# When the Vector engine prepares the gate and output biases for the recurrent scan

A Trainium2 kernel in raw Bass, reviewed for correctness before it was run.

## The reference

~~~python
import numpy as np
import jax
import jax.numpy as jnp
def _softmax(x, axis=-1):
    return jax.nn.softmax(x, axis=axis)
def _gelu(x):
    return jax.nn.gelu(x, approximate=True)
def _silu(x):
    return jax.nn.silu(x)
def _sigmoid(x):
    return jax.nn.sigmoid(x)
def _layernorm(x, axis=-1, eps=1e-05):
    m = jnp.mean(x, axis=axis, keepdims=True)
    v = jnp.var(x, axis=axis, keepdims=True)
    return (x - m) / jnp.sqrt(v + eps)
def _scatter_add(tgt, idx, src, axis=0):
    return tgt.at[idx].add(src)
def _segment_sum(src, seg, n):
    return jax.ops.segment_sum(src, seg, n)
kernel_name = 'mk_lm_tower_d1_tok_ids512_r4_2b10d1'
def setup_inputs(seed: int=0):
    np.random.seed(seed)
    _w = jnp.asarray
    def _rec_inputs():
        import jax
        import jax.numpy as jnp
        _rk = jax.random.key(seed)
        x = jax.random.randint(jax.random.fold_in(_rk, 1), (32, 512), 0, 12564, jnp.int32)
        return x
    x = _rec_inputs()
    def _L0_tok_setup():
        import jax, jax.numpy as jnp
        import numpy as np
        VOCAB, D, B, S, E = (50257, 128, 8, 512, 5)
        L_CONST = 1000000000.0
        key = jax.random.key(seed)
        k = jax.random.split(key, 5)
        return {'input_ids': jax.random.randint(k[0], (B, S), 0, VOCAB, dtype=jnp.int64), 'emb_table': jax.random.normal(k[1], (VOCAB, D), dtype=jnp.float32), 'gate_table': jax.random.uniform(k[2], (VOCAB, 1), dtype=jnp.float32, minval=0.001, maxval=1.0), 'expert_w': jax.random.normal(k[3], (E, D, D), dtype=jnp.float32) * 0.02, 'expert_b': jax.random.normal(k[4], (E, D), dtype=jnp.float32) * 0.02}
    _L0_tok_all = _L0_tok_setup()
    _L0_tok_in = {k: v for k, v in _L0_tok_all.items() if k in ('emb_table', 'gate_table', 'expert_w', 'expert_b')}
    del _L0_tok_all
    def _L0_attn_setup():
        import jax, jax.numpy as jnp
        import numpy as np
        B, S, D = (8, 512, 128)
        key = jax.random.key(seed)
        k1, k2 = jax.random.split(key)
        lstm_out = jax.random.normal(k1, (B, S, D), dtype=jnp.float32)
        limit = float(np.sqrt(6.0 / (D + D)))
        attention_weights = jax.random.uniform(k2, (D, D), dtype=jnp.float32, minval=-limit, maxval=limit)
        return {'lstm_out': lstm_out, 'attention_weights': attention_weights}
    _L0_attn_all = _L0_attn_setup()
    _L0_attn_in = {k: v for k, v in _L0_attn_all.items() if k in ('attention_weights',)}
    del _L0_attn_all
    def _L0_ffn_setup():
        import jax, jax.numpy as jnp
        import numpy as np
        B, T, D, H = (64, 128, 128, 256)
        def _linear_params(key, out_dim, in_dim):
            kw, kb = jax.random.split(key)
            bound = 1.0 / np.sqrt(in_dim)
            W = jax.random.uniform(kw, (out_dim, in_dim), jnp.float32, -bound, bound)
            b = jax.random.uniform(kb, (out_dim,), jnp.float32, -bound, bound)
            return (W, b)
        key = jax.random.key(seed)
        ks = jax.random.split(key, 8)
        x = jax.random.normal(ks[0], (B, T, D), jnp.float32)
        Wuz, buz = _linear_params(ks[1], H, D)
        Wwz, bwz = _linear_params(ks[2], H, H)
        Wur, bur = _linear_params(ks[3], H, D)
        Wwr, bwr = _linear_params(ks[4], H, H)
        Wu, bu = _linear_params(ks[5], H, D)
        Ww, bw = _linear_params(ks[6], H, H)
        Wo, bo = _linear_params(ks[7], D, H)
        return dict(x=x, Wuz=Wuz, buz=buz, Wwz=Wwz, bwz=bwz, Wur=Wur, bur=bur, Wwr=Wwr, bwr=bwr, Wu=Wu, bu=bu, Ww=Ww, bw=bw, Wo=Wo, bo=bo)
    _L0_ffn_all = _L0_ffn_setup()
    _L0_ffn_in = {k: v for k, v in _L0_ffn_all.items() if k in ('Wuz', 'buz', 'Wwz', 'bwz', 'Wur', 'bur', 'Wwr', 'bwr', 'Wu', 'bu', 'Ww', 'bw', 'Wo', 'bo')}
    del _L0_ffn_all
    return {'x': x, 'L0_tok_emb_table': _L0_tok_in['emb_table'], 'L0_tok_gate_table': _L0_tok_in['gate_table'], 'L0_tok_expert_w': _L0_tok_in['expert_w'], 'L0_tok_expert_b': _L0_tok_in['expert_b'], 'L0_attn_attention_weights': _L0_attn_in['attention_weights'], 'L0_ffn_Wuz': _L0_ffn_in['Wuz'], 'L0_ffn_buz': _L0_ffn_in['buz'], 'L0_ffn_Wwz': _L0_ffn_in['Wwz'], 'L0_ffn_bwz': _L0_ffn_in['bwz'], 'L0_ffn_Wur': _L0_ffn_in['Wur'], 'L0_ffn_bur': _L0_ffn_in['bur'], 'L0_ffn_Wwr': _L0_ffn_in['Wwr'], 'L0_ffn_bwr': _L0_ffn_in['bwr'], 'L0_ffn_Wu': _L0_ffn_in['Wu'], 'L0_ffn_bu': _L0_ffn_in['bu'], 'L0_ffn_Ww': _L0_ffn_in['Ww'], 'L0_ffn_bw': _L0_ffn_in['bw'], 'L0_ffn_Wo': _L0_ffn_in['Wo'], 'L0_ffn_bo': _L0_ffn_in['bo']}
def reference(x, L0_tok_emb_table, L0_tok_gate_table, L0_tok_expert_w, L0_tok_expert_b, L0_attn_attention_weights, L0_ffn_Wuz, L0_ffn_buz, L0_ffn_Wwz, L0_ffn_bwz, L0_ffn_Wur, L0_ffn_bur, L0_ffn_Wwr, L0_ffn_bwr, L0_ffn_Wu, L0_ffn_bu, L0_ffn_Ww, L0_ffn_bw, L0_ffn_Wo, L0_ffn_bo):
    import jax
    import jax.numpy as jnp
    def _L0_tok_ref(input_ids, emb_table, gate_table, expert_w, expert_b):
        import jax, jax.numpy as jnp
        import numpy as np
        VOCAB, D, B, S, E = (50257, 128, 8, 512, 5)
        L_CONST = 1000000000.0
        d = emb_table.shape[1]
        n_exp = expert_w.shape[0]
        data = emb_table[input_ids]
        gate = gate_table[input_ids] * d
        idx_arr = jnp.arange(d, dtype=gate.dtype)
        frac = (L_CONST * gate - jnp.floor(L_CONST * gate)) / L_CONST
        mask = (idx_arr[None, None, :] < gate).astype(gate.dtype) + frac
        divisor = float(d // n_exp)
        eidx = jnp.clip(jnp.floor_divide(mask.sum(-1), divisor).astype(jnp.int32), 0, n_exp - 1)
        xm = data * mask
        y_all = jnp.einsum('bsd,eod->bseo', xm, expert_w) + expert_b[None, None]
        onehot = jax.nn.one_hot(eidx, n_exp, dtype=xm.dtype)
        return jnp.einsum('bseo,bse->bso', y_all, onehot)
    def _L0_attn_ref(lstm_out, attention_weights):
        import jax, jax.numpy as jnp
        import numpy as np
        B, S, D = (8, 512, 128)
        proj = jnp.einsum('bsd,de->bse', lstm_out, attention_weights)
        scores = jnp.tanh(jnp.einsum('bsd,btd->bst', proj, lstm_out))
        attn = jax.nn.softmax(scores, axis=-1)
        return jnp.einsum('bst,btd->bsd', attn, lstm_out)
    def _L0_ffn_ref(x, Wuz, buz, Wwz, bwz, Wur, bur, Wwr, bwr, Wu, bu, Ww, bw, Wo, bo):
        import jax, jax.numpy as jnp
        import numpy as np
        B, T, D, H = (64, 128, 128, 256)
        def _linear_params(key, out_dim, in_dim):
            kw, kb = jax.random.split(key)
            bound = 1.0 / np.sqrt(in_dim)
            W = jax.random.uniform(kw, (out_dim, in_dim), jnp.float32, -bound, bound)
            b = jax.random.uniform(kb, (out_dim,), jnp.float32, -bound, bound)
            return (W, b)
        b_, t_, _ = x.shape
        h_dim = Wwz.shape[0]
        xz = (jnp.einsum('btd,hd->bth', x, Wuz) + buz).transpose(1, 0, 2)
        xr = (jnp.einsum('btd,hd->bth', x, Wur) + bur).transpose(1, 0, 2)
        xc = (jnp.einsum('btd,hd->bth', x, Wu) + bu).transpose(1, 0, 2)
        def step(h, inp):
            xz_t, xr_t, xc_t = inp
            z = jax.nn.sigmoid(xz_t + h @ Wwz.T + bwz)
            r = jax.nn.sigmoid(xr_t + h @ Wwr.T + bwr)
            c = jnp.tanh(xc_t + h * r @ Ww.T + bw)
            h_new = z * h + (1.0 - z) * c
            return (h_new, h_new)
        h0 = jnp.zeros((b_, h_dim), x.dtype)
        _, hs = jax.lax.scan(step, h0, (xz, xr, xc))
        out = jax.nn.sigmoid(jnp.einsum('tbh,dh->btd', hs, Wo) + bo)
        return out
    h = _L0_tok_ref(x, L0_tok_emb_table, L0_tok_gate_table, L0_tok_expert_w, L0_tok_expert_b)
    h = h + _L0_attn_ref(_layernorm(h, axis=-1), L0_attn_attention_weights)
    h = h + _L0_ffn_ref(_layernorm(h, axis=-1), L0_ffn_Wuz, L0_ffn_buz, L0_ffn_Wwz, L0_ffn_bwz, L0_ffn_Wur, L0_ffn_bur, L0_ffn_Wwr, L0_ffn_bwr, L0_ffn_Wu, L0_ffn_bu, L0_ffn_Ww, L0_ffn_bw, L0_ffn_Wo, L0_ffn_bo)
    return h
_drawn_inputs = setup_inputs
def setup_inputs(seed=0):
    import zlib
    import numpy as np
    out = dict(_drawn_inputs(seed))
    spreads = {}
    factors = {'L0_ffn_Wuz': 3.051,
     'L0_ffn_buz': 27.833,
     'L0_ffn_Wwz': 8.0,
     'L0_ffn_bwz': 36.981,
     'L0_ffn_Wur': 8.0,
     'L0_ffn_bur': 43.791,
     'L0_ffn_Wwr': 8.0,
     'L0_ffn_bwr': 62.123,
     'L0_ffn_bu': 5.876,
     'L0_ffn_Ww': 2.924,
     'L0_ffn_bw': 7.62,
     'L0_ffn_bo': 3.236}
    for name, (base, spread) in spreads.items():
        noise = np.random.default_rng([zlib.crc32(name.encode()), seed]).standard_normal(out[name].shape)
        drawn = base * np.exp(spread * noise) if base else spread * noise
        out[name] = jnp.asarray(drawn.astype(out[name].dtype))
    for name, factor in factors.items():
        out[name] = (out[name] * factor).astype(out[name].dtype)
    return out
~~~

## The kernel before

This version passed the check below.

~~~python
from contextlib import ExitStack
import concourse.bass as bass
from concourse import mybir
F32 = mybir.dt.float32
F16 = mybir.dt.float16
BF16 = mybir.dt.bfloat16
I32 = mybir.dt.int32
U32 = mybir.dt.uint32
ALU = mybir.AluOpType
ACT = mybir.ActivationFunctionType
AX_X = mybir.AxisListType.X
RMAX = bass.bass_isa.ReduceOp.max
P = 128
B, S, D, H, E = 32, 512, 128, 256, 5
T = S // P
ROW = D + 1
KC = H // P
GS = 4
GC = GS * B
BODY = 2 * GS
BIG = float(2 ** 23)
L_CONST = 1e9
EXPERT_SPAN = D // E
EXPERT_FROM = [float(EXPERT_SPAN * e - 1) for e in range(E)]
EPS = 1e-5
SMALLEST_SCALE = 2.0 ** -12
EXPONENT_BITS = 0x7F800000
def tower_kernel(nc, x_cols, table, expert_wT, expert_b, attn_w, wxT, bx, bh, whT, woT, bo, consts, out):
    h2_dram = nc.dram_tensor("residual_scratch", (B, S, D), F32, kind="Internal").ap()
    with ExitStack() as ctx:
        def sb(name, shape, dt=F32):
            return ctx.enter_context(nc.sbuf_tensor(name, shape, dt))
        def sem(name):
            return ctx.enter_context(nc.semaphore(name))
        bank = [ctx.enter_context(nc.psum_tensor(f"bank{i}", [P, 512], F32)) for i in range(8)]
        const = sb("const", [P, 2 * P + 7])
        ident, unit = const[:, 0:P], const[:, P:2 * P]
        row_from = const[:, 2 * P:2 * P + 1]
        exp_part = [const[:, 2 * P + 1 + i:2 * P + 2 + i] for i in range(3)]
        one_part = [const[:, 2 * P + 4 + i:2 * P + 5 + i] for i in range(3)]
        ones16 = sb("ones16", [P, P], BF16)
        token_id = sb("token_id", [P, B * T], I32)
        w_expert = sb("w_expert", [P, E, D])
        w_expert_in = sb("w_expert_in", [P, E, D])
        w_attn = sb("w_attn", [P, D])
        w_x = sb("w_x", [P, 3, H])
        w_h_in = sb("w_h_in", [P, 3, KC, H])
        w_h = sb("w_h", [P, 2, 3, KC, H], F16)
        w_o_in = sb("w_o_in", [P, KC, D])
        w_o = sb("w_o", [P, KC, D])
        NBIAS = 3 * H + 2 * D
        bias_in = sb("bias_in", [P, NBIAS])
        bias_less = sb("bias_less", [P, NBIAS])
        bias_rest = sb("bias_rest", [P, 3, NBIAS])
        bias_part = sb("bias_part", [P, 3, NBIAS], BF16)
        bias_sum = sb("bias_sum", [P, 3, NBIAS], BF16)
        bias_x, bias_o = bias_sum[:, 2, 0:3 * H], bias_sum[:, 2, 3 * H:3 * H + D]
        bias_e = bias_sum[:, 2, 3 * H + D:NBIAS]
        scales = sb("scales", [P, 8])
        w_max, w_min, w_abs, w_all, w_clamp, h_scale, h_scale2, w_scale = (scales[:, i:i + 1] for i in range(8))
        neg_h_scale = sb("neg_h_scale", [P, 1])
        ids_now = sb("ids_now", [P, 2, T], I32)
        emb = sb("emb", [P, 2, T, ROW])
        gate = sb("gate", [P, 2, T])
        frac = sb("frac", [P, 2, T])
        gwork = sb("gwork", [P, 8, T])
        mask = sb("mask", [P, T, P])
        xm = sb("xm", [P, T, P])
        xmT = sb("xmT", [P, T * P])
        kept = sb("kept", [P, E - 1, T * P])
        bias_row = sb("bias_row", [P, T * P], BF16)
        h1 = sb("h1", [P, 2, T, P])
        stat1, stat2 = sb("stat1", [P, T, 6]), sb("stat2", [P, T, 6])
        mv1, mv2 = sb("mv1", [P, T, 2]), sb("mv2", [P, T, 2])
        var1, var2 = sb("var1", [P, T]), sb("var2", [P, T])
        rstd1, rstd2 = sb("rstd1", [P, T]), sb("rstd2", [P, T])
        minus_half = sb("minus_half", [P, T])
        xn = sb("xn", [P, 2, T, ROW])
        xnT = sb("xnT", [P, T * P])
        projT = sb("projT", [P, T * P])
        th = sb("th", [P, T, T * P])
        ex = sb("ex", [P, T, T * P])
        rsum = sb("rsum", [P, T])
        h2 = sb("h2", [P, 2, T, P])
        xf = sb("xf", [P, T, P])
        scan_x = sb("scan_x", [P, (S + GS) * B])
        h32 = sb("h32", [P, KC, BODY * B])
        h_a, h_b = sb("h_a", [P, KC, B], F16), sb("h_b", [P, KC, B], F16)
        r, z, c = sb("r", [P, KC, B]), sb("z", [P, KC, B]), sb("c", [P, KC, B])
        rh, rh_a, rh_b = sb("rh", [P, KC, B]), sb("rh_a", [P, KC, B], F16), sb("rh_b", [P, KC, B], F16)
        zh, zh_a, zh_b = sb("zh", [P, KC, B]), sb("zh_a", [P, KC, B], F16), sb("zh_b", [P, KC, B], F16)
        omz = sb("omz", [P, KC, B])
        u, u_a, u_b = sb("u", [P, KC, B]), sb("u_a", [P, KC, B], F16), sb("u_b", [P, KC, B], F16)
        res = sb("res", [P, 2, D])
        sig = sb("sig", [P, 2, D])
        fin = sb("fin", [P, 2, D])
        s_ids, s_in, s_wh = sem("s_ids"), sem("s_in"), sem("s_wh")
        s_bias_e, s_bias = sem("s_bias_e"), sem("s_bias")
        s_zero, s_dve, s_pool0 = sem("s_zero"), sem("s_dve"), sem("s_pool0")
        s_front, s_max, s_scan = sem("s_front"), sem("s_max"), sem("s_scan")
        front = {n: sem("f_" + n) for n in (
            "ids", "gate0", "gate", "mask", "xm", "xm_t", "gate_t", "xmT", "kept", "bias_row", "y", "h1", "bn1",
            "mv1", "var1", "rstd1", "xn", "xn_t", "xnT", "proj", "projT", "att", "rsum", "h2", "bn2", "mv2", "var2",
            "rstd2", "xf", "xf_t", "scan_x")}
        f_emb = [sem(f"f_emb{i}") for i in range(2)]
        f_store = [sem(f"f_store{i}") for i in range(2)]
        f_score = [sem(f"f_score{t}") for t in range(T)]
        f_tanh = [sem(f"f_tanh{t}") for t in range(T)]
        f_exp = [sem(f"f_exp{t}") for t in range(T)]
        g = {n: sem("g_" + n) for n in (
            "r_pre", "z_pre", "c_pre", "r", "z", "c", "rh", "rh_a", "rh_b", "zh", "zh_a", "zh_b", "omz",
            "u", "u_a", "u_b", "h", "h_a", "h_b", "o_pre", "o_sig", "o_fin")}
        o_res = [sem(f"o_res{i}") for i in range(2)]
        o_store = [sem(f"o_store{i}") for i in range(2)]
        tT, gT, sc, y_bank, o_bank, misc = bank[0], bank[1], bank[2:4], bank[4], bank[5:7], bank[7]
        pre_r = [bank[i][:, 0:KC * GC].rearrange("p (m n) -> p m n", m=KC) for i in (0, 1)]
        pre_z = [bank[i][:, 0:KC * GC].rearrange("p (m n) -> p m n", m=KC) for i in (2, 3)]
        pre_c = [bank[i][:, 0:KC * GC].rearrange("p (m n) -> p m n", m=KC) for i in (4, 5)]
        pre_o = [bank[i][:, 0:D] for i in (6, 7)]
        def rows(eng, base):
            if isinstance(base, int):
                return lambda k: base + k
            cache = {}
            def at(k):
                if k not in cache:
                    cache[k] = eng.snap(base + k)
                return cache[k]
            return at
        def wait(eng, s, value):
            if not (isinstance(value, int) and value <= 0):
                eng.wait_ge(s, value)
        def wait_apart(eng, s, value, constants, count):
            if not isinstance(value, int):
                value = eng.to_reg(value)
            eng.wait_ge(constants, count)
            wait(eng, s, value)
        def landed(eng, i, at):
            base = at(0)
            if isinstance(base, int):
                return 16 * T * (base // 2 + 1)
            return eng.snap((base - i % 2) * (8 * T) + 16 * T)
        def gate_steps(eng, at, per_row, k):
            base = at(0)
            return base * per_row + k if isinstance(base, int) else eng.snap(base * per_row + k)
        def stored(eng, i, at):
            base = at(0)
            if isinstance(base, int):
                return 16 * (base // 2)
            return eng.snap((base - i % 2) * 8)
        def front_schedule(eng, stages, scan_constants={}):
            for i in range(-3, 4):
                stages(i, rows(eng, i))
            with eng.Fori(2, B // 2 - 2) as n:
                for p in range(2):
                    at = rows(eng, eng.snap(n * 2 + p))
                    stages(4 + p, at)
            for i in range(B - 4, B + 1):
                stages(i, rows(eng, i))
                if i in scan_constants:
                    scan_constants[i]()
        def is_row(i):
            return 0 <= i < B
        def scan_schedule(eng, body):
            for n in range(2):
                body(rows(eng, n * BODY), rows(eng, n * 2), rows(eng, n * 16), n == 0)
            with eng.Fori(2, S // BODY) as n:
                body(rows(eng, eng.snap(n * BODY)), rows(eng, eng.snap(n * 2)), rows(eng, eng.snap(n * 16)), False)
        block = ctx.enter_context(nc.Block())
        @block.sync
        def _(sp):
            sp.dma_start(token_id[:], x_cols).then_inc(s_ids, 16)
            sp.dma_start(const[:], consts).then_inc(s_in, 16)
            sp.dma_start(w_expert_in[:], expert_wT).then_inc(s_in, 16)
            sp.dma_start(w_attn[:], attn_w).then_inc(s_in, 16)
            sp.wait_ge(s_zero, 2)
            xo = slice(3 * H, 3 * H + D)
            xe = slice(3 * H + D, NBIAS)
            for i in range(3):
                sp.dma_start(bias_in[E * i:E * i + E, xe], expert_b).then_inc(s_bias_e, 16)
                sp.dma_start(bias_less[E * i + 1:E * i + E, xe], expert_b[0:E - 1, :]).then_inc(s_bias_e, 16)
            for i in range(3):
                sp.dma_start(bias_in[i:i + 1, 0:3 * H], bx).then_inc(s_bias, 16)
                sp.dma_start(bias_less[i:i + 1, 0:3 * H], bh).then_inc(s_bias, 16)
                sp.dma_start(bias_in[i:i + 1, xo], bo).then_inc(s_bias, 16)
            sp.dma_start(w_x[:], wxT).then_inc(s_wh, 16)
            sp.dma_start(w_h_in[:], whT).then_inc(s_wh, 16)
            sp.dma_start(w_o_in[:], woT).then_inc(s_wh, 16)
            def store_residual(i, at):
                if 0 <= i < B:
                    sp.wait_ge(front["h2"], at(1))
                    dst = h2_dram[bass.ds(at(0), 1), :, :].rearrange("b (j p) d -> p (b j) d", p=P)
                    sp.dma_start(dst, h2[:, i % 2]).then_inc(f_store[i % 2], 16)
            front_schedule(sp, store_residual)
            for i in range(2):
                sp.wait_ge(f_store[i], 16 * (B // 2))
            def rows_of(dram, at, q):
                return dram.rearrange("b s d -> s b d")[bass.ds(at(GS * q), GS), :, :]
            def results(at, group, load, first):
                for q in range(2):
                    if not first:
                        sp.wait_ge(g["o_fin"], group(q - 1))
                        sp.dma_start(rows_before(out, at, q), fin[:, q]).then_inc(o_store[q], 16)
                    sp.dma_start(res[:, q], rows_of(h2_dram, at, q)).then_inc(o_res[q], 16)
            def rows_before(dram, at, q):
                return dram.rearrange("b s d -> s b d")[bass.ds(at(GS * q - BODY), GS), :, :]
            scan_schedule(sp, results)
            for q in range(2):
                sp.wait_ge(g["o_fin"], S // GS - 1 + q)
                sp.dma_start(rows_of(out, lambda k: S - BODY + k, q), fin[:, q]).then_inc(o_store[q], 16)
            for q in range(2):
                sp.wait_ge(o_store[q], 16 * (S // BODY))
        @block.gpsimd
        def _(pool):
            nc.gpsimd.memset(minus_half[:], -0.5).then_inc(s_pool0, 1)
            pool.wait_ge(s_ids, 16)
            def pick_ids(i, at):
                q = i % 2
                nc.gpsimd.tensor_copy(ids_now[:, q], token_id[:, bass.ds(at(0) * T, T)]).then_inc(front["ids"], 1)
                wait_apart(pool, front["ids"], at(1), s_pool0, 1)
                wait(pool, front["xm"], at(-1))
            def gather(i, tiles):
                q = i % 2
                for j in tiles:
                    sent = nc.gpsimd.indirect_dma_start(
                        out=emb[:, q, j, :], out_offset=None, in_=table,
                        in_offset=bass.IndirectOffsetOnAxis(ap=ids_now[:, q, j:j + 1].bitcast(U32), axis=0))
                    sent.then_inc(f_emb[q], 16)
            chain = [0]
            def gates(i, at):
                q = i % 2
                lands = landed(pool, i, at)
                row_before = at(-1) if isinstance(at(-1), int) else pool.to_reg(at(-1))
                wait_apart(pool, f_emb[q], lands, s_pool0, 1)
                wait(pool, front["gate_t"], row_before)
                ts, tt, w = nc.gpsimd.tensor_scalar, nc.gpsimd.tensor_tensor, gwork
                steps = [
                    lambda: ts(gate[:, q], emb[:, q, :, D], float(D), None, ALU.mult),
                    lambda: ts(w[:, 0], gate[:, q], L_CONST, BIG, ALU.mult, ALU.min),
                    lambda: ts(w[:, 1], w[:, 0], -BIG, None, ALU.max),
                    lambda: ts(w[:, 2], w[:, 1], 0.0, BIG, ALU.max, ALU.add),
                    lambda: ts(w[:, 3], w[:, 1], 0.0, -BIG, ALU.min, ALU.add),
                    lambda: ts(w[:, 3], w[:, 3], BIG, None, ALU.add),
                    lambda: ts(w[:, 2], w[:, 2], -BIG, None, ALU.add),
                    lambda: tt(w[:, 4], w[:, 2], w[:, 3], ALU.add),
                    lambda: tt(w[:, 5], w[:, 4], w[:, 1], ALU.subtract),
                    lambda: ts(w[:, 6], w[:, 5], 0.0, None, ALU.is_gt),
                    lambda: tt(w[:, 7], w[:, 6], w[:, 5], ALU.subtract),
                    lambda: ts(frac[:, q], w[:, 7], 1.0 / L_CONST, None, ALU.mult),
                ]
                for k, step in enumerate(steps):
                    step().then_inc(front["gate0"] if k < len(steps) - 1 else front["gate"], 1)
                    if k < len(steps) - 1:
                        wait_apart(pool, front["gate0"], gate_steps(pool, at, len(steps) - 1, k + 1), s_pool0, 1)
            def power(i, at, var, rstd, which, reader):
                pool.wait_ge(front["var" + which], at(1))
                wait(pool, front[reader], at(0))
                nc.gpsimd.tensor_tensor(rstd[:], var[:], minus_half[:], ALU.pow).then_inc(front["rstd" + which], 1)
            def stages(i, at):
                if is_row(i + 2):
                    gates(i + 2, lambda k: at(k + 2))
                if is_row(i + 3):
                    pick_ids(i + 3, lambda k: at(k + 3))
                    gather(i + 3, (0, 1))
                if is_row(i - 1):
                    power(i - 1, lambda k: at(k - 1), var2, rstd2, "2", "xf")
                if is_row(i + 3):
                    gather(i + 3, (2, 3))
                if is_row(i + 1):
                    power(i + 1, lambda k: at(k + 1), var1, rstd1, "1", "xn")
            pool.wait_ge(s_pool0, 1)
            def largest():
                pool.wait_ge(s_max, 3)
                nc.gpsimd.partition_all_reduce(w_all, w_abs, P, RMAX).then_inc(s_max, 1)
            front_schedule(pool, stages, {B - 2: largest})
            def results(at, group, load, first):
                for q in range(2):
                    if not (first and q == 0):
                        output(group(q), load, q)
            def output(count, load, q):
                o = 1 - q
                pool.wait_ge(g["o_sig"], count)
                pool.wait_ge(o_res[o], load(16 if o == 0 else 0))
                wait(pool, o_store[o], load(0 if o == 0 else -16))
                nc.gpsimd.tensor_tensor(fin[:, o], sig[:, o], res[:, o], ALU.add).then_inc(g["o_fin"], 1)
            scan_schedule(pool, results)
            output(S // GS, lambda k: 16 * (S // BODY) + k, 0)
        @block.scalar
        def _(act):
            def copy(dst, src, s):
                nc.scalar.copy(dst, src).then_inc(s, 1)
            def stages(i, at):
                if is_row(i):
                    act.wait_ge(front["xn_t"], at(1))
                    copy(xnT[:], misc[:], front["xnT"])
                    act.wait_ge(front["proj"], at(1))
                    copy(projT[:], sc[1][:], front["projT"])
                if is_row(i + 1):
                    act.wait_ge(front["y"], at(2))
                    if i >= 1:
                        act.wait_ge(front["h2"], at(0))
                    copy(h1[:, (i + 1) % 2].rearrange("p t d -> p (t d)"), y_bank[:], front["h1"])
                if is_row(i + 2):
                    act.wait_ge(front["xm_t"], at(3))
                    wait(act, front["y"], at(2))
                    copy(xmT[:], tT[:], front["xmT"])
                if is_row(i):
                    for t in range(T + 1):
                        if t < T:
                            act.wait_ge(f_score[t], at(1))
                            nc.scalar.activation(th[:, t], sc[t % 2][:], ACT.Tanh).then_inc(f_tanh[t], 1)
                        if t >= 1:
                            act.wait_ge(f_tanh[t - 1], at(1))
                            nc.scalar.activation(ex[:, t - 1], th[:, t - 1], ACT.Exp).then_inc(f_exp[t - 1], 1)
                if is_row(i - 1):
                    act.wait_ge(front["xf_t"], at(0))
                    dst = scan_x[:, 0:S * B].rearrange("p (s b) -> p s b", b=B)[:, :, bass.ds(at(-1), 1)]
                    copy(dst.rearrange("p s b -> p (s b)"), misc[:], front["scan_x"])
            front_schedule(act, stages)
            def scan(at, group, load, first):
                for s in range(BODY):
                    q, k = s // GS, s % GS * B
                    now = at(s + 1)
                    act.wait_ge(g["r_pre"], now)
                    nc.scalar.activation(r[:], pre_r[q][:, :, k:k + B], ACT.Sigmoid).then_inc(g["r"], 1)
                    act.wait_ge(g["z_pre"], now)
                    nc.scalar.activation(z[:], pre_z[q][:, :, k:k + B], ACT.Sigmoid).then_inc(g["z"], 1)
                    act.wait_ge(g["z"], now)
                    nc.scalar.activation(omz[:], z[:], ACT.Identity, scale=neg_h_scale[:], bias=h_scale2).then_inc(g["omz"], 1)
                    act.wait_ge(g["c_pre"], now)
                    nc.scalar.activation(c[:], pre_c[q][:, :, k:k + B], ACT.Tanh).then_inc(g["c"], 1)
                    if s % GS == 1 and not (first and q == 0):
                        output(group(q), group(q - 2), q)
            def output(count, used, q):
                o = 1 - q
                act.wait_ge(g["o_pre"], count)
                wait(act, g["o_fin"], used)
                nc.scalar.activation(sig[:, o], pre_o[o], ACT.Sigmoid).then_inc(g["o_sig"], 1)
            scan_schedule(act, scan)
            output(S // GS, S // GS - 2, 0)
        @block.vector
        def _(dve):
            v = nc.vector
            done = [0]
            def then_wait(ins):
                done[0] += 1
                ins.then_inc(s_dve, 1)
                dve.wait_ge(s_dve, done[0])
            v.memset(bias_in[:], 0.0).then_inc(s_zero, 1)
            v.memset(bias_less[:], 0.0).then_inc(s_zero, 1)
            v.memset(scan_x[:, S * B:], 0.0).then_inc(s_front, 1)
            v.memset(xn[:, :, :, D:ROW], 1.0).then_inc(s_front, 1)
            v.memset(ones16[:], 1.0).then_inc(s_front, 1)
            dve.wait_ge(s_in, 48)
            v.tensor_copy(w_expert[:, 0], w_expert_in[:, 0]).then_inc(s_front, 1)
            v.tensor_tensor(w_expert[:, 1:E], w_expert_in[:, 1:E], w_expert_in[:, 0:E - 1], ALU.subtract).then_inc(s_front, 1)
            def bias_rows(cols, pick, op):
                then_wait(v.tensor_tensor(bias_rest[:, 0, cols], bias_in[:, cols], bias_less[:, cols], op))
                for k in range(3):
                    then_wait(v.tensor_copy(bias_part[:, k, cols], bias_rest[:, k, cols]))
                    if k < 2:
                        then_wait(v.tensor_tensor(bias_rest[:, k + 1, cols], bias_rest[:, k, cols], bias_part[:, k, cols],
                                                  ALU.subtract))
                then_wait(v.tensor_scalar(bias_sum[:, 0, cols], bias_part[:, 0, cols], pick[0], None, ALU.mult))
                for k in (1, 2):
                    then_wait(v.scalar_tensor_tensor(out=bias_sum[:, k, cols], in0=bias_part[:, k, cols], scalar=pick[k],
                                                     in1=bias_sum[:, k - 1, cols], op0=ALU.mult, op1=ALU.add))
            dve.wait_ge(s_bias_e, 16 * 6)
            bias_rows(slice(3 * H + D, NBIAS), exp_part, ALU.subtract)
            flat = w_h_in[:].rearrange("p a b c -> p (a b c)")
            def gate_biases():
                dve.wait_ge(s_bias, 16 * 9)
                bias_rows(slice(0, 3 * H + D), one_part, ALU.add)
            def weight_magnitudes():
                dve.wait_ge(s_wh, 48)
                v.tensor_reduce(w_max, flat, AX_X, ALU.max).then_inc(s_max, 1)
                v.tensor_reduce(w_min, flat, AX_X, ALU.min).then_inc(s_max, 1)
                dve.wait_ge(s_max, 2)
                v.scalar_tensor_tensor(out=w_abs, in0=w_min, scalar=-1.0, in1=w_max, op0=ALU.mult, op1=ALU.max).then_inc(s_max, 1)
                v.memset(h32[:], 0.0).then_inc(g["h"], 1)
                for t_, s_ in ((u_a, "u_a"), (u_b, "u_b"), (h_a, "h_a"), (h_b, "h_b")):
                    v.memset(t_[:], 0.0).then_inc(g[s_], 1)
            def weight_parts():
                dve.wait_ge(s_max, 4)
                then_wait(v.tensor_scalar(w_clamp, w_all, SMALLEST_SCALE, None, ALU.max))
                then_wait(v.tensor_scalar(h_scale.bitcast(U32), w_clamp.bitcast(U32), EXPONENT_BITS, None, ALU.bitwise_and))
                then_wait(v.tensor_scalar(h_scale2, h_scale, 2.0, None, ALU.mult))
                then_wait(v.reciprocal(w_scale, h_scale2))
                v.tensor_scalar(neg_h_scale[:], h_scale, -2.0, None, ALU.mult).then_inc(s_scan, 1)
                part = w_h[:].rearrange("p s a b c -> p s (a b c)")
                then_wait(v.tensor_scalar(part[:, 0], flat, w_scale, None, ALU.mult))
                v.scalar_tensor_tensor(out=part[:, 1], in0=flat, scalar=w_scale, in1=part[:, 0],
                                       op0=ALU.mult, op1=ALU.subtract).then_inc(s_scan, 1)
                v.tensor_scalar(w_o[:], w_o_in[:], w_scale, None, ALU.mult).then_inc(s_scan, 1)
            def masked(i, at):
                q = i % 2
                dve.wait_ge(front["gate"], at(1))
                dve.wait_ge(f_emb[q], landed(dve, i, at))
                for j in range(T):
                    last = v.tensor_scalar(mask[:, j], unit, gate[:, q, j:j + 1], frac[:, q, j:j + 1], ALU.is_lt, ALU.add)
                last.then_inc(front["mask"], 1)
                dve.wait_ge(front["mask"], at(1))
                wait(dve, front["xm_t"], at(0))
                v.tensor_tensor(xm[:], mask[:], emb[:, q, :, 0:D], ALU.mult).then_inc(front["xm"], 1)
            def residual(i, at):
                q = i % 2
                dve.wait_ge(front["att"], at(1))
                sums = [o_bank[k][:, 0:2 * ROW].rearrange("p (t d) -> p t d", t=2) for k in range(2)]
                v.reciprocal(rsum[:, 0:2], sums[0][:, :, D])
                v.reciprocal(rsum[:, 2:4], sums[1][:, :, D]).then_inc(front["rsum"], 1)
                dve.wait_ge(front["rsum"], at(1))
                wait(dve, f_store[q], stored(dve, i, at))
                for j in range(T):
                    last = v.scalar_tensor_tensor(out=h2[:, q, j], in0=sums[j // 2][:, j % 2, 0:D], scalar=rsum[:, j:j + 1],
                                                  in1=h1[:, q, j], op0=ALU.mult, op1=ALU.add)
                last.then_inc(front["h2"], 1)
                dve.wait_ge(front["h2"], at(1))
                statistics(i, at, h2[:, q], stat2, mv2, var2, "2")
            def statistics(i, at, src, stat, mv, var, which):
                for j in range(T):
                    last = v.bn_stats(stat[:, j], src[:, j])
                last.then_inc(front["bn" + which], 1)
                wait_apart(dve, front["bn" + which], at(1), s_front, 5)
                for j in range(T):
                    last = v.bn_aggr(mv[:, j], stat[:, j])
                last.then_inc(front["mv" + which], 1)
                dve.wait_ge(front["mv" + which], at(1))
                wait(dve, front["rstd" + which], at(0))
                v.tensor_scalar(var[:], mv[:, :, 1], EPS, None, ALU.add).then_inc(front["var" + which], 1)
            def normalise(i, at, dst, src, mv, rstd, which, s):
                dve.wait_ge(front["rstd" + which], at(1))
                for j in range(T):
                    last = v.tensor_scalar(dst[:, j, 0:D], src[:, j], mv[:, j, 0:1], rstd[:, j:j + 1], ALU.subtract, ALU.mult)
                last.then_inc(front[s], 1)
            def experts(i, at):
                dve.wait_ge(front["gate_t"], at(1))
                dve.wait_ge(front["xmT"], at(1))
                wait(dve, front["y"], at(0))
                v.tensor_scalar(bias_row[:], gT[:], row_from, None, ALU.is_gt).then_inc(front["bias_row"], 1)
                for e in range(1, E):
                    last = v.scalar_tensor_tensor(out=kept[:, e - 1], in0=gT[:], scalar=EXPERT_FROM[e], in1=xmT[:],
                                                  op0=ALU.is_gt, op1=ALU.mult)
                last.then_inc(front["kept"], 1)
            def stages(i, at):
                nxt = lambda k: at(k + 1)
                prev = lambda k: at(k - 1)
                if is_row(i - 1):
                    residual(i - 1, prev)
                if is_row(i + 2):
                    masked(i + 2, lambda k: at(k + 2))
                if is_row(i - 1):
                    wait(dve, front["xf_t"], prev(0))
                    normalise(i - 1, prev, xf[:], h2[:, (i - 1) % 2], mv2, rstd2, "2", "xf")
                if is_row(i + 1):
                    dve.wait_ge(front["h1"], nxt(1))
                    statistics(i + 1, nxt, h1[:, (i + 1) % 2], stat1, mv1, var1, "1")
                    if i >= 1:
                        dve.wait_ge(front["att"], at(0))
                    normalise(i + 1, nxt, xn[:, (i + 1) % 2], h1[:, (i + 1) % 2], mv1, rstd1, "1", "xn")
                if is_row(i + 2):
                    experts(i + 2, lambda k: at(k + 2))
            front_schedule(dve, stages, {B - 4: gate_biases, B - 3: weight_magnitudes, B - 1: weight_parts})
            def scan(at, group, load, first):
                for s in range(BODY):
                    q = s // GS
                    now, nxt = at(s + 1), at(s + 2)
                    old = h32[:, :, (s - 1) % BODY * B:(s - 1) % BODY * B + B]
                    new = h32[:, :, s * B:s * B + B]
                    dve.wait_ge(g["r"], now)
                    v.tensor_tensor(rh_a[:], r[:], old, ALU.mult).then_inc(g["rh_a"], 1)
                    v.tensor_tensor(rh[:], r[:], old, ALU.mult).then_inc(g["rh"], 1)
                    dve.wait_ge(g["rh"], now)
                    v.tensor_tensor(rh_b[:], rh[:], rh_a[:], ALU.subtract).then_inc(g["rh_b"], 1)
                    dve.wait_ge(g["z"], now)
                    v.tensor_tensor(zh_a[:], z[:], old, ALU.mult).then_inc(g["zh_a"], 1)
                    v.tensor_tensor(zh[:], z[:], old, ALU.mult).then_inc(g["zh"], 1)
                    dve.wait_ge(g["zh"], now)
                    v.tensor_tensor(zh_b[:], zh[:], zh_a[:], ALU.subtract).then_inc(g["zh_b"], 1)
                    dve.wait_ge(g["c"], now)
                    v.tensor_tensor(u_a[:], c[:], omz[:], ALU.mult).then_inc(g["u_a"], 1)
                    v.tensor_tensor(u[:], c[:], omz[:], ALU.mult).then_inc(g["u"], 1)
                    dve.wait_ge(g["u"], now)
                    v.tensor_tensor(u_b[:], u[:], u_a[:], ALU.subtract).then_inc(g["u_b"], 1)
                    v.tensor_tensor(new, u[:], zh[:], ALU.add).then_inc(g["h"], 1)
                    v.tensor_tensor(h_a[:], u[:], zh[:], ALU.add).then_inc(g["h_a"], 1)
                    dve.wait_ge(g["h_a"], nxt)
                    v.tensor_tensor(h_b[:], new, h_a[:], ALU.subtract).then_inc(g["h_b"], 1)
            scan_schedule(dve, scan)
        @block.tensor
        def _(pe):
            mm = nc.tensor.matmul
            pe.wait_ge(s_front, 5)
            def transposes(dst, src, s):
                for j in range(T):
                    last = nc.tensor.transpose(dst[:, j * P:(j + 1) * P], src(j), ident)
                last.then_inc(s, 1)
            def stages(i, at):
                q = i % 2
                def experts(tiles):
                    if tiles[0] == 0:
                        pe.wait_ge(front["kept"], at(2))
                        wait(pe, front["h1"], at(1))
                    for j in tiles:
                        cols = slice(j * P, (j + 1) * P)
                        mm(y_bank[:, cols], xmT[:, cols], w_expert[:, 0], start=True, stop=False)
                        mm(y_bank[:, cols], bias_row[:, cols], bias_e, start=False, stop=False)
                        for e in range(1, E):
                            last = mm(y_bank[:, cols], kept[:, e - 1, cols], w_expert[:, e], start=False, stop=(e == E - 1))
                    if tiles[-1] == T - 1:
                        last.then_inc(front["y"], 1)
                if is_row(i):
                    pe.wait_ge(front["xn"], at(1))
                    wait(pe, front["scan_x"], at(-1))
                    transposes(misc, lambda j: xn[:, q, j, 0:D], front["xn_t"])
                if is_row(i + 1):
                    experts((0, 1))
                if is_row(i):
                    pe.wait_ge(front["xnT"], at(1))
                    wait(pe, f_tanh[T - 1], at(0))
                    mm(sc[1][:], w_attn[:], xnT[:], start=True, stop=True).then_inc(front["proj"], 1)
                if is_row(i + 1):
                    experts((2, 3))
                if is_row(i + 2):
                    pe.wait_ge(front["xm"], at(3))
                    wait(pe, front["xmT"], at(2))
                    transposes(tT, lambda j: xm[:, j], front["xm_t"])
                if is_row(i):
                    pe.wait_ge(front["projT"], at(1))
                    for t in range(T):
                        if t >= 2:
                            pe.wait_ge(f_tanh[t - 2], at(1))
                        elif t == 0:
                            wait(pe, f_tanh[t + 2], at(0))
                        mm(sc[t % 2][:], xnT[:, t * P:(t + 1) * P], projT[:], start=True, stop=True).then_inc(f_score[t], 1)
                if is_row(i - 1):
                    pe.wait_ge(front["xf"], at(0))
                    if i == B:
                        pe.wait_ge(front["scan_x"], at(-1))
                    transposes(misc, lambda j: xf[:, j], front["xf_t"])
                if is_row(i + 2):
                    wait(pe, front["kept"], at(2))
                    transposes(gT, lambda j: gate[:, q, j:j + 1].to_broadcast([P, P]), front["gate_t"])
                if is_row(i):
                    wait(pe, front["h2"], at(0))
                    for t in range(T):
                        pe.wait_ge(f_exp[t], at(1))
                        for j in range(T):
                            dst = o_bank[j // 2][:, j % 2 * ROW:j % 2 * ROW + ROW]
                            last = mm(dst, ex[:, t, j * P:(j + 1) * P], xn[:, q, t, :], start=(t == 0 and j % 2 == 0),
                                      stop=(t == T - 1), skip_group_check=True)
                    last.then_inc(front["att"], 1)
            front_schedule(pe, stages)
            pe.wait_ge(front["scan_x"], B)
            pe.wait_ge(s_scan, 3)
            def acc(dst, w, x, first=False, last=False):
                return mm(dst, w, x, start=first, stop=last, skip_group_check=True)
            def project(gate_n, m, pre, cols):
                units = slice(m * P, (m + 1) * P)
                acc(pre[:, m, :], w_x[:, gate_n, units], scan_x[:, cols], first=(m == 0))
                acc(pre[:, m, :], bias_x[:, gate_n * H + m * P:gate_n * H + (m + 1) * P], ones16[:], last=True)
            def recur(gate_n, pre, k, x):
                for m in range(KC):
                    for c_ in range(KC):
                        for part_ in range(2):
                            last = acc(pre[:, m, k:k + B], w_h[:, part_, gate_n, c_, m * P:(m + 1) * P], x[:, c_, :], last=True)
                return last
            Z, R, C = 0, 1, 2
            for gate_n, pre in ((R, pre_r), (Z, pre_z), (C, pre_c)):
                for m in range(KC):
                    project(gate_n, m, pre[0], slice(0, GC))
            def out_product(o, half, hist):
                acc(pre_o[o], h32[:, hist, o * GC:(o + 1) * GC], w_o[:, hist, :], first=(hist == 0))
                if half == 1:
                    return acc(pre_o[o], ones16[:], bias_o, last=True)
            def scan(at, group, load, first):
                for s in range(BODY):
                    q, k = s // GS, s % GS
                    o, cols = 1 - q, slice(k * B, k * B + B)
                    now = at(s + 1)
                    if k == 0:
                        ahead = at(GS * (q + 1))
                        cols_ahead = slice(ahead * B, ahead * B + GC) if isinstance(ahead, int) else \
                            bass.ds(pe.snap(ahead * B), GC)
                    def side(second):
                        if k == 0:
                            if first and q == 0:
                                return
                            if not second:
                                wait(pe, g["o_sig"], group(q - 2))
                                pe.wait_ge(g["h"], now)
                                out_product(o, 0, 0)
                            else:
                                out_product(o, 1, 1).then_inc(g["o_pre"], 1)
                        else:
                            gate_n, pre = ((R, pre_r), (Z, pre_z), (C, pre_c))[k - 1]
                            project(gate_n, 1 if second else 0, pre[1 - q], cols_ahead)
                    pe.wait_ge(g["u_a"], now)
                    recur(R, pre_r[q], k * B, u_a)
                    pe.wait_ge(g["u_b"], now)
                    recur(R, pre_r[q], k * B, u_b).then_inc(g["r_pre"], 1)
                    pe.wait_ge(g["h_a"], now)
                    recur(Z, pre_z[q], k * B, h_a)
                    pe.wait_ge(g["h_b"], now)
                    recur(Z, pre_z[q], k * B, h_b).then_inc(g["z_pre"], 1)
                    side(False)
                    pe.wait_ge(g["rh_a"], now)
                    recur(C, pre_c[q], k * B, rh_a)
                    pe.wait_ge(g["rh_b"], now)
                    recur(C, pre_c[q], k * B, rh_b).then_inc(g["c_pre"], 1)
                    side(True)
                    q2, k2 = (s + 1) % BODY // GS, (s + 1) % GS * B
                    pe.wait_ge(g["zh_a"], now)
                    recur(R, pre_r[q2], k2, zh_a)
                    pe.wait_ge(g["zh_b"], now)
                    recur(R, pre_r[q2], k2, zh_b)
            scan_schedule(pe, scan)
            wait(pe, g["o_sig"], S // GS - 2)
            pe.wait_ge(g["h"], S + 1)
            out_product(1, 0, 0)
            out_product(1, 1, 1).then_inc(g["o_pre"], 1)
def kernel(**inputs):
    import numpy as np
    import concourse.bacc as bacc
    from concourse.bass_utils import run_bass_kernel_spmd
    a = {k: np.asarray(v) for k, v in inputs.items()}
    f = {k.removeprefix("L0_ffn_"): v for k, v in a.items() if k.startswith("L0_ffn_")}
    def partitions(w):
        return w.reshape(-1, P, w.shape[1]).transpose(1, 0, 2)
    row = np.arange(P)
    consts = np.zeros((P, 2 * P + 7), np.float32)
    consts[:, 0:P] = np.eye(P)
    consts[:, P:2 * P] = row[None, :]
    rows_of_parts = row < 3 * E
    consts[:, 2 * P] = np.where(rows_of_parts, np.where(row % E == 0, -3e38, (D // E) * (row % E) - 1), 3e38)
    for i in range(3):
        consts[:, 2 * P + 1 + i] = rows_of_parts & (row // E == i)
        consts[:, 2 * P + 4 + i] = row == i
    arrays = {
        "x_cols": a["x"].reshape(B * T, P).T,
        "table": np.concatenate([a["L0_tok_emb_table"], a["L0_tok_gate_table"]], axis=1),
        "expert_wT": a["L0_tok_expert_w"].transpose(2, 0, 1),
        "expert_b": a["L0_tok_expert_b"],
        "attn_w": a["L0_attn_attention_weights"],
        "wxT": np.stack([f[n].T for n in ("Wuz", "Wur", "Wu")], axis=1),
        "bx": np.concatenate([f["buz"], f["bur"], f["bu"]])[None],
        "bh": np.concatenate([f["bwz"], f["bwr"], f["bw"]])[None],
        "whT": np.stack([partitions(f[n].T) for n in ("Wwz", "Wwr", "Ww")], axis=1),
        "woT": partitions(f["Wo"].T),
        "bo": f["bo"][None],
        "consts": consts,
    }
    arrays = {k: np.ascontiguousarray(v) for k, v in arrays.items()}
    nc = bacc.Bacc("TRN2", target_bir_lowering=False, num_devices=1)
    args = [nc.dram_tensor(k, v.shape, mybir.dt.from_np(v.dtype), kind="ExternalInput").ap() for k, v in arrays.items()]
    out = nc.dram_tensor("out", (B, S, D), F32, kind="ExternalOutput").ap()
    tower_kernel(nc, *args, out)
    return run_bass_kernel_spmd(nc, [arrays], core_ids=[0]).results[0]["out"]
~~~

## The change

The recurrent scan adds its input, hidden and output biases through the tensor engine as three BF16 parts, which the Vector engine builds in `gate_biases`. The change moves that preparation from the drain of the attention front to its warm-up, at trip -1, where the Vector engine has fewer rows to serve. The tail then holds only the weight magnitudes and the weight split, so the scan can begin sooner. The arithmetic of the biases stays as it was.

~~~diff
--- before.py
+++ after.py
@@ -457,9 +457,9 @@
                         dve.wait_ge(front["att"], at(0))
                     normalise(i + 1, nxt, xn[:, (i + 1) % 2], h1[:, (i + 1) % 2], mv1, rstd1, "1", "xn")
                 if is_row(i + 2):
                     experts(i + 2, lambda k: at(k + 2))
-            front_schedule(dve, stages, {B - 4: gate_biases, B - 3: weight_magnitudes, B - 1: weight_parts})
+            front_schedule(dve, stages, {-1: gate_biases, B - 3: weight_magnitudes, B - 1: weight_parts})
             def scan(at, group, load, first):
                 for s in range(BODY):
                     q = s // GS
                     now, nxt = at(s + 1), at(s + 2)
~~~

## The check

The check is the build for the chip, then a run in the instruction-level simulator with its race detector on. The run must end, and the outputs must be finite and agree with the reference within bounds. The ways it can end:

A. it passes
B. a data race: two accesses to the same memory (SBUF, PSUM or DRAM) that nothing orders, a PSUM bank conflict among them
C. a semaphore race: a wait that different increments can meet, or an increment or clear that is not ordered with a wait and can change what the wait sees
D. deadlock or hang: instructions wait on each other for ever, whether the build finds the cycle, the simulator stops, or the run times out
E. NaN or inf turns up in an output or on the way
F. wrong values: finite, but they differ from the reference by more than the check allows
G. a read of memory that was never written or still holds another tile's data, or an access out of bounds
H. the build refuses the kernel: no space, an operand or instruction that the hardware rules do not allow, or a check of the builder such as low-precision accumulation
I. the chip stops the program with an error

## The review, before the run

The only edit is one key in the dictionary that the Vector engine passes to `front_schedule`, so the first question is which trips consult that dictionary.

**Does the hook run?** `front_schedule` has three parts.
- The warm-up `for i in range(-3, 4)` calls `stages(i, rows(eng, i))` and nothing else.
- The `Fori` body also calls only `stages`.
- Only the drain, `for i in range(B - 4, B + 1)`, contains `if i in scan_constants: scan_constants[i]()`.

With B = 32 the drain runs i = 28 to 32. The keys are now -1, 29 and 31. Keys 29 and 31 match, but -1 is never tested. `gate_biases` is therefore never emitted, and its old key, B - 4 = 28, is gone.

**Who else writes those columns?** `bias_x` and `bias_o` are views of `bias_sum[:, 2, ...]`, columns 0 to 3H + D = 896.
- The only writer of `bias_sum` is `bias_rows`.
- Its remaining call is `bias_rows(slice(3 * H + D, NBIAS), exp_part, ALU.subtract)`, which covers columns 896 to 1023.
- No memset touches `bias_sum`; the zero fills are on `bias_in` and `bias_less`.
- All tensors stay open in one `ExitStack`, so no other tensor supplies these bytes.

**Who reads them?** After `pe.wait_ge(s_scan, 3)`, the PE prologue calls `project` six times. The first call, gate R with m = 0, issues `acc(pre[:, m, :], bias_x[...], ones16[:], last=True)`. Its stationary operand is columns 256 to 383 over all 128 partitions, none of them ever written.

The simulator holds NaN there. The product contracts over every partition, so NaN enters the `pre_r[0]` accumulator. The first Sigmoid then gives NaN `r`, followed by `rh`, `c` and the whole state. `out_product` reads `bias_o` in the same way. Zero bias was never a fallback: the zeros for the unused partitions would also have come from `bias_rows`.

**Does something stop the run earlier?**
- `s_dve`: `done[0]` counts emitted instructions. One `bias_rows` makes nine, so `weight_parts` now waits for 10 to 14 instead of 19 to 23. The counts agree and nothing hangs.
- `s_bias`: nine DMAs raise it to 144 and no one waits. They write `bias_in` and `bias_less` after `sp.wait_ge(s_zero, 2)`, so they follow the memsets. Nothing reads those columns any more, so no data race on them appears.
- `s_bias_e`: six DMAs give 96, matching `16 * 6`. The expert biases are intact.
- `s_max`: three Vector increments, then one from `largest` at trip 30. `weight_parts` at trip 31 waits for 4. Unchanged.
- `s_scan`: three increments in `weight_parts` match the PE wait. Because `weight_parts` follows the `s_wh` wait of 48, `w_x` and `w_h_in` have landed. `ones16` is covered by `s_front` at 5.
- The initial `g["h"]`, `u_a`, `u_b`, `h_a` and `h_b` increments are in `weight_magnitudes` at trip 29, which still runs.
- PSUM banks, row semaphores and the front's buffers are unchanged. Shapes and dtypes are legal, so the build has no evident reason to object.

**Least trust:** the key `-1` against the single loop that reads `scan_constants`. No line closes this suspicion. The remaining doubt is how it is reported: the cause is a read of unwritten SBUF, but that memory reads as NaN, so the visible event is most likely a non-finite value at the first bias matmul or the first Sigmoid after it.

Chances: A 1%, B 1%, C 1%, D 1%, E 52%, F 2%, G 40%, H 1%, I 1%.

Forecast: E

## The result

The version read memory that it had not written, or went out of bounds.

~~~text
RuntimeError: Attempt to read data for sbuf tensor bias_sum (id: 21) accessed memory that's uninitialized
~~~

## The repair

A later version passed the same check. Against the failing version:

~~~diff
--- before.py
+++ after.py
@@ -150,6 +150,8 @@
         def front_schedule(eng, stages, scan_constants={}):
             for i in range(-3, 4):
                 stages(i, rows(eng, i))
+                if i in scan_constants:
+                    scan_constants[i]()
             with eng.Fori(2, B // 2 - 2) as n:
                 for p in range(2):
                     at = rows(eng, eng.snap(n * 2 + p))
~~~

## Why

The fault is a key that no loop looks up. The change registers the bias preparation as `{-1: gate_biases, B - 3: weight_magnitudes, B - 1: weight_parts}`. In the failing version `front_schedule` consults that dictionary in one place, the drain loop `for i in range(B - 4, B + 1):`, through `if i in scan_constants:`. With B = 32 that loop runs i = 28 to 32.

The warm-up loop `for i in range(-3, 4):` does reach i = -1, but it only called `stages(i, rows(eng, i))`. The key -1 was accepted without complaint and `gate_biases` was never emitted. The old key, `B - 4` = 28, had been inside the drain.

The consequence for `bias_sum` follows from its columns.
- NBIAS is 3·256 + 2·128 = 1024.
- `gate_biases` fills columns 0 to 895 through `bias_rows(slice(0, 3 * H + D), one_part, ALU.add)`.
- The other call covers only 896 to 1023, the expert part.
- Nothing else writes `bias_sum`. The zero memsets are on `bias_in` and `bias_less`.

The readers of the missing columns remained. `bias_x` is plane 2, columns 0 to 767, and `bias_o` is plane 2, columns 768 to 895. In the tensor engine's code order the first such read is in the prologue after `pe.wait_ge(s_scan, 3)`. `project` runs for gate R with m = 0 and takes columns 256 to 383 of `bias_x` as the stationary operand.

No wait holds that read back. The three `s_scan` increments come from `weight_parts`, which is still emitted at trip 31. `s_dve` still agrees with its waits too, because `done[0]` counts only emitted instructions. So the kernel built, the front could run through, and the simulator refused a read of "sbuf tensor bias_sum" as "memory that's uninitialized".

The repair adds two lines to the warm-up loop: `if i in scan_constants:` and `scan_constants[i]()`. Now key -1 is found after `stages(-1, ...)`, and the Vector engine emits `gate_biases` there. It waits on `s_bias` for 144, which is supplied by the nine DMAs that the sync engine issues before it enters its own front.

Every step of `bias_rows` is followed by its own wait on `s_dve`, and `weight_parts` comes later on the same engine. The existing `s_scan` wait therefore orders the bias writes before the first `project`. This is a cure: the missing writes now happen, and no check is silenced.

Both added lines belong to the cure. They change no other engine's program. GpSimd passes `{B - 2: largest}`, key 30, outside -3 to 3, and the rest pass nothing. The repair does not cover the `Fori` body, trips 4 to 27. A key there would still be dropped silently (not run).

The message names the tensor but not the instruction, the columns or the engine. That the first `project` is the read refused comes from code order and is not shown by the tool. No run shows whether moving the work to trip -1 shortens the kernel.

## On a chip

Yes, the chip would compute wrong results, unless the leftover bytes happened to be right: the gate and output products would take whatever bytes lie in `bias_sum` on all 128 partitions, and the real biases would be absent even if those bytes were zero. This rests on the code, where nothing writes those columns. What SBUF would hold there on a chip is not shown.

## The review in hindsight

The review found the exact cause under "Does the hook run?": it listed the drain's trips, 28 to 32, and saw that key -1 is never tested. It then traced the unwritten columns to `bias_x`, and its counts for `s_dve`, `s_max` and `s_scan` hold. It chose another letter, however, giving E 52% and G 40%.

The step that went wrong is "that memory reads as NaN, so the visible event is most likely a non-finite value at the first bias matmul or the first Sigmoid after it". It assumed that the fill value would travel through the arithmetic before anything objected.

Its own trace put a read of never-written SBUF ahead of every NaN that could be produced. The question was which failure comes first, and the read is the earlier event. A whole stationary operand with no writer at all fits the description of G directly, while a NaN is only its consequence. The code alone does not say which event the simulator reports, so this was a doubt between two letters for one cause.

## What to carry to other kernels

When a hook moves to another trip by its key in a table, find every loop that looks the table up and check that the new key lies in one of those ranges. With a lookup like `if i in scan_constants:`, a key outside them removes the work without an error, and counters kept while emitting, like `done[0]`, shrink along with it, so matching waits do not show that the work was emitted. Then list the writers of each tensor that the hook filled: in the run above, a tensor engine operand left without a writer was reported as an uninitialized read, not as NaN.
